# A change to a kernel

A Trainium2 kernel in raw Bass. Each change is traced through the code before it is run; then its result is given, and at the end why.

## The inputs

From the reference program:

~~~python
kernel_name = 'mk_adaln_d1_jaxref_r4_91c680'
~~~

The reference program's inputs, by name, type and shape:

~~~text
L0_attn_x: float32 [16, 512, 256]
L0_attn_Wq: float32 [512, 256]
L0_attn_Wkv_down: float32 [64, 256]
L0_attn_Wk_up: float32 [512, 64]
L0_attn_Wv_up: float32 [512, 64]
L0_attn_Wo: float32 [256, 512]
L0_ffn_Wr: float32 [256, 8]
L0_ffn_br: float32 [8]
L0_ffn_W1: float32 [8, 256, 1024]
L0_ffn_b1: float32 [8, 1024]
L0_ffn_W2: float32 [8, 1024, 256]
L0_ffn_b2: float32 [8, 256]
L0_ffn_gamma: float32 [256]
L0_ffn_beta: float32 [256]
L0_ffn_token_mask: int32 [4, 512]
L0_c: float32 [16, 256]
L0_wmod: float32 [256, 1536]
~~~

## The kernel

This version passes the check below. Parts that the changes do not touch are left out, as marked.

~~~python
import math
from contextlib import ExitStack
import concourse.bass as bass
from concourse import mybir
F32, F32R, F16 = mybir.dt.float32, mybir.dt.float32r, mybir.dt.float16
U32, I32 = mybir.dt.uint32, mybir.dt.int32
ALU, ACT, AX = mybir.AluOpType, mybir.ActivationFunctionType, mybir.AxisListType
P = 128
NB, T, D = 16, 512, 256
H, R = 8, 64
KC = D // P
TC = T // P
NT = NB * T
NCH = NT // P
E, F = 8, 1024
CAP = -(-NT * 5 // (E * 4))
BLK = 256
SPARES = BLK
EPS = 1e-5
UNITS = H * TC
BIG = 127 * P
NDIG, HALF_BITS, BASE, BY_DVE = 10, 15, 8, 4
EARLY = NB - 2
QUART = NT // 4
NBLV = CAP // BLK
def weight(d):
    return float(BASE ** (NDIG // 2 - 1 - d % (NDIG // 2)) << (HALF_BITS if d < NDIG // 2 else 0))
class Stream:
    def __init__(self, sem, per, step, base):
        self.sem, self.per, self.step, self.base = sem, per, step, base
    def done(self, ins):
        ins.then_inc(self.sem, self.step)
    def wait(self, eng, b, k):
        value = b * (self.per * self.step) + (k + 1) * self.step + self.base
        if not isinstance(value, int) or value > self.base:
            eng.wait_ge(self.sem, value)
def start(eng, streams):
    for stream in streams:
        if stream.base:
            eng.sem_inc(stream.sem, stream.base)
def snap(eng, x):
    return x if isinstance(x, int) else eng.snap(x)
class PairStream:
    def __init__(self, sem, parity):
        self.sem, self.parity = sem, parity
    def done(self, ins):
        ins.then_inc(self.sem, 16)
    def wait(self, eng, b):
        eng.wait_ge(self.sem, b * 8 + (16 - 8 * self.parity))
class TopTwo:
    STEPS, EXP_FROM, EXP_TO = 20, 7, 12
    def __init__(self, m, batches, wide, small, s_dd, s_exp):
        self.b, self.n = batches, batches.stop - batches.start
        self.logits = m["LOGITS"][:, :, batches, :]
        self.eq, self.oh1, self.oh2, self.l2 = (x.rearrange("p (q b e) -> p q b e", q=TC, e=E) for x in wide)
        self.m1, self.m2, self.i1, self.i2, self.ex, self.w1, self.w2, self.den = (x.rearrange("p (q b) -> p q b", q=TC) for x in small)
        self.rank = m["RANK8"][:, :].unsqueeze(1).unsqueeze(1).broadcast_to([P, TC, self.n, E])
        self.s_dd, self.s_exp = s_dd, s_exp
    def each(self, x):
        return x.unsqueeze(3).broadcast_to([P, TC, self.n, E])
    def exponential(self, act):
        act.wait_ge(self.s_dd, 1)
        act.activation(self.ex, self.den, ACT.Exp).then_inc(self.s_exp, 1)
    def step(self, dve, k, link):
        L, eq, oh1, oh2, l2 = self.logits, self.eq, self.oh1, self.oh2, self.l2
# ... lines 66 to 79 left out
        elif k == 7:
            link(dve.tensor_tensor(self.den, self.m2, self.m1, ALU.subtract))
            dve.sem_inc(self.s_dd, 1)
        elif k == 8:
# ... lines 84 to 90 left out
        elif k == 12:
            dve.wait_ge(self.s_exp, 1)
            link(dve.tensor_scalar(self.den, self.ex, 1.0, None, ALU.add))
        elif k == 13:
            link(dve.reciprocal(self.w1, self.den))
        elif k == 14:
            link(dve.tensor_tensor(self.w2, self.ex, self.w1, ALU.mult))
# ... lines 98 to 108 left out
    def __init__(self, eng, sem):
        self.eng, self.sem, self.n = eng, sem, 0
    def __call__(self, ins):
        ins.then_inc(self.sem, 1)
        self.n += 1
        self.eng.wait_ge(self.sem, self.n)
def hi_lo_matmul(eng, out, lhs, rhs, first=True, last=True):
    eng.matmul(out, lhs[0], rhs[0], start=first, stop=False)
    eng.matmul(out, lhs[0], rhs[1], start=False, stop=False)
    return eng.matmul(out, lhs[1], rhs[0], start=False, stop=last)
def build_program(nc, ap, out):
    top = ExitStack()
    with top:
        def sb(name, shape, dt=F32, ctx=top):
            return ctx.enter_context(nc.sbuf_tensor(name, shape, dt))
        def sem(name, ctx=top):
            return ctx.enter_context(nc.semaphore(name))
        PS = top.enter_context(nc.psum_tensor("PS", [P, 8, 512], F32))
        h2_dram = nc.dram_tensor("h2_rows", [NT + SPARES, D + E], F32).ap()
        acc_dram = nc.dram_tensor("acc_rows", [NT + SPARES, D], F32).ap()
        mod_dram = nc.dram_tensor("mod_rows", [NB, 5, D], F32).ap()
# ... lines 130 to 139 left out
            def sba(name, shape, dt=F32):
                return sb(name, shape, dt, attn)
# ... lines 142 to 147 left out
                    ("SA", [P, KC, NB], F32), ("CA1", [P, KC, NB], F32),
                    ("K2", [P, 2, T], F32R), ("Q2", [P, H, T], F32R),
                    ("V1", [P, 2, TC, R], F32), ("ONE", [P, R], F32)):
                m[k] = sba(k, shape, dt)
            m["s_xin"] = [PairStream(sem(f"xin{j}"), j) for j in range(2)]
            attention(nc, ap, m, sem, sba)
        m["GBG"], m["s_gbg"] = sb("GBG", [P, NB, D]), sem("tgbg")
        m["INFO"], m["GATEp"] = sb("INFO", [1, 3 * E + 2], I32), sb("GATEp", [P, 7])
        m["s_w1"], m["s_w2"], m["s_b"] = Stream(sem("fw1"), 1, 16, 0), Stream(sem("fw2"), 1, 16, 0), sem("fb")
        with nc.Block() as block:
            with ExitStack() as kept:
                def sbk(name, shape, dt=F32):
                    return sb(name, shape, dt, kept)
                m["IDX"] = sbk("IDX", [P, E * CAP // P], U32)
                m["W1F"], m["W2F"] = sbk("W1F", [P, KC, F]), sbk("W2F", [P, F // P, D])
                m["B1R"], m["B2"] = sbk("B1R", [E * F // P, P]), sbk("B2", [P, E, D])
                expert_tiles(m, sem, sbk)
                with ExitStack() as tiles, nc.allow_low_precision(reason="counts of at most 512 are exact in 16 bits"):
                    route(nc, ap, m, sem, lambda name, shape, dt=F32: sb(name, shape, dt, tiles), block)
                with ExitStack() as tiles:
                    experts(nc, ap, m, sem, lambda name, shape, dt=F32: sb(name, shape, dt, tiles), block)
            with ExitStack() as tiles:
                last_norm(nc, out, m, sem, lambda name, shape, dt=F32: sb(name, shape, dt, tiles), block)
def attention(nc, ap, m, sem, sb):
    PS, IDENT, X1, LOGITS = m["PS"], m["IDENT"], m["X1"], m["LOGITS"]
    AH, AL, DH, DL, GH, GL, WR, BR = (m[k] for k in ("AH", "AL", "DH", "DL", "GH", "GL", "WR", "BR"))
    x_rows = ap["L0_attn_x"].rearrange("b (c p) n -> p (b c) n", p=P)
    NHI, NLO = sb("NHI", [P, KC, T], F32R), sb("NLO", [P, KC, T], F32R)
    MODB = sb("MODB", [P, 4, D])
    K1, K2 = sb("K1", [P, 2, T], F32R), m["K2"]
    V1, ONE = m["V1"], m["ONE"]
    Q1, Q2 = sb("Q1", [P, H, T], F32R), m["Q2"]
    NMAX, MROW = sb("NMAX", [P, 2, 2 * TC]), sb("MROW", [2 * TC, P], F32R)
    PF, SF = sb("PF", [P, 2 * TC, T]), sb("SF", [P, 2, 2, T])
    SPAN = (NB - 4) * TC * D
    def late(offset, *shape, rows=P):
        size = math.prod(shape)
        assert offset + size <= SPAN
        flat = X1[0:rows, 4 * TC:NCH, :].rearrange("p c n -> p (c n)")[:, offset:offset + size]
        if len(shape) == 2:
            return flat.rearrange("p (j n) -> p j n", j=shape[0])
        return flat
    WQ, WK, WD = late(0, H, D, rows=R), late(2048, H, R, rows=R), late(2560, D, rows=R)
    C, SG, ST = late(2816, D, rows=NB), late(3072, D, rows=NB), late(3328, KC, NB)
    DIFF, DIFM = late(3360, P).bitcast(I32), late(3488, P).bitcast(I32)
    WM, WO, WV = late(3616, KC, 6 * D), late(6688, KC, H * R), late(7712, H // 2, R)
    WOT, GB, MR = late(8224, H // 2, D), late(9248, 2, D, rows=NB), late(9760, 5, D, rows=NB)
    MA = late(11040, 2, D, rows=NB)
    SIGN, COUNT, MID2 = late(11680, BASE), late(11688, BASE), late(11696, 2, BASE)
    ECOLI = late(11712, 1).bitcast(I32)
    ZERO = MODB[:, :, :].rearrange("p j n -> p (j n)")[:, 0:D + E]
    silu_ps = PS[:, 0, 0:KC * NB].rearrange("p (k b) -> p k b", k=KC)
    modt_ps = PS[:, 1, 0:4 * NB].rearrange("p (j b) -> p j b", j=4)
    wdt_ps = PS[:, 2, 0:KC * R].rearrange("p (k r) -> p k r", k=KC)
    def pair_ps(j):
        return PS[:, 3 * (j // 2), (j % 2) * D:(j % 2 + 1) * D]
    s_c, s_wmt, s_wa, s_wm, s_wo, s_gb, s_wr = (sem(x) for x in ("s_c", "s_wmt", "s_wa", "s_wm", "s_wo", "s_gb", "s_wr"))
    s_id, s_zero, s_const, s_keypad, s_pad, s_diff, s_mask = (sem(x) for x in ("s_id", "s_zero", "s_const", "s_keypad", "s_pad", "s_diff", "s_mask"))
    s_rc = sem("s_rc")
    s_pset, s_aset, s_dset, s_mr, s_out = (sem(x) for x in ("s_pset", "s_aset", "s_dset", "s_mr", "s_setout"))
    SILU_T, MODT, WDT, A_DONE, WOT_T, G_DONE, MODS = range(1, 8)
    SILU, DH_DONE, AH_DONE, WOT_DONE, GH_DONE, RAW_DONE = 1, 3, 5, 7, 9, 13
    ST_DONE, SA_DONE, DL_DONE, AL_DONE, GL_DONE = 1, 3, 5, 7, 9
    XF, RDEN = sb("XF", [P, T]), sb("RDEN", [P, T // 32])
    XH, XL = sb("XH", [P, H // 2, T], F32R), sb("XL", [P, H // 2, T], F32R)
    XN1, H2 = sb("XN1", [P, TC, D]), sb("H2", [P, TC, D])
    LTF = sb("LTF", [P, T])
    YT = sb("YT", [P, 2, D])
    NF, H2T = sb("NF", [P, KC, T]), sb("H2T", [P, TC, KC, P])
    GATE = sb("GATE", [P, 16])
    NS6, MV = sb("NS6", [P, 2 * TC, 6]), sb("MV", [P, 2 * TC, 2])
    NV, NY, NTMP, NB1 = (sb(x, [P, 2 * TC]) for x in ("NV", "NY", "NTMP", "NB1"))
    EPSC, HALF, ONE5, NEG1 = (m[x] for x in ("EPSC", "HALF", "ONE5", "NEG1"))
    n4, n1 = TC * EARLY * E, TC * EARLY
    flat = [x[:, :, :].rearrange("p k n -> p (k n)") for x in (NF, XN1)]
    s_top = sem("s_top")
    early = TopTwo(m, slice(0, EARLY), [x[:, j * n4:(j + 1) * n4] for x in flat for j in range(2)],
                   [LTF[:, j * n1:(j + 1) * n1] for j in range(8)], sem("s_topd"), sem("s_tope"))
    TOP_AT, TOP_EXP = [(NB - 1, 12 + k) for k in range(20)], (NB - 1, 21)
    streams = []
    def S(name, per, step=1, base=1):
        streams.append(Stream(sem(name), per, step, base))
        return streams[-1]
    s_st, s_mx = S("st", UNITS), S("mx", UNITS)
    s_pv, s_den, s_sum = S("pv", TC * (H // 2)), S("den", H // 2), S("sum", (TC - 1) * H)
    s_mt, s_q, s_proj, s_n1t, s_lat, s_vt, s_h2t, s_lg = (
        S("mt", H // 2), S("q", 4), S("proj", TC), S("n1t", KC), S("lat", 1), S("vt", 1), S("h2t", TC), S("lg", 1))
    s_exp, s_qhi, s_latc, s_v, s_nf = S("exp", UNITS), S("qhi", 16), S("latc", 3), S("vv", 1), S("nf", KC)
    s_xn1, s_xn2, s_h2c, s_xhi, s_mrow = S("xn1", TC), S("xn2", TC), S("h2c", TC), S("xhi", H // 2), S("mrow", H // 2)
    s_mred, s_x, s_qlo, s_nhi, s_klo = S("mred", UNITS), S("x", 4 * (H // 2)), S("qlo", 8), S("nhi", KC), S("klo", 1)
    s_y, s_x1, s_lgc = S("y", TC), S("x1", TC), S("lgc", 1)
    s_xlo = S("xlo", H // 2)
    NORM_OPS = 9
    s_stat = [S("stat1", 2 * TC), S("stat2", 2 * TC)]
    s_norm = S("norm", NORM_OPS)
    FINAL_OPS = 6
    s_fnorm = [sem(f"fnorm{j}") for j in range(2)]
    s_hmul, s_hadd, s_gbb, s_nlo = S("hmul", TC), S("hadd", TC), S("gbb", TC), S("nlo", KC)
    s_xin = m["s_xin"]
    s_modin = [PairStream(sem(f"modin{j}"), j) for j in range(2)]
    s_mdma, m["s_h2out"] = S("mdma", H // 2, 16), S("h2out", 2, 16)
    s_h2out = m["s_h2out"]
    def st_bank(n):
        return PS[:, n % 2, :]
    def mx_bank(n):
        return PS[:, 2 + n % 2, :]
    def num_bank(p):
        return PS[:, 4 + p % 2, :]
    def split(u):
        return u // (2 * TC), u % 2, u % (2 * TC) // 2
    def values_read(eng, b, u):
        p, odd, c = split(u)
        s_pv.wait(eng, b, TC * p + c)
        s_sum.wait(eng, b, 2 * (TC - 1) * p + 2 * max(c - 1, 0) + odd)
    def due(slots, b, n):
        return [(c, b - at // UNITS) for c, at in enumerate(slots) if at % UNITS == n and exists(b - at // UNITS)]
    def scale_of(b):
        return b + 2
    AHEAD, PV_AT, ADD_LAG, DIV_AT, XH_AT, NORM_AT, MOD_AT, OUT_AT = 13, 4, 2, 12, 16, 19, 41, 63
    STAT_AT, XN1_AT, XN2_AT, H2_AT, GBB_AT = (2, 6, 6, 9), (2, 2, 4, 5), (50, 51, 52, 53), (52, 55, 57, 59), (58, 62, 71, 72)
    AT = {("mrow", 1): 4, ("mrow", 2): 12, ("mrow", 3): 20, ("mrow", 0): -4, ("den", 0): 12, ("den", 1): 20, ("den", 2): 28,
          ("den", 3): 36, ("q", 0): -17, ("q", 1): -10, ("q", 2): -2, ("q", 3): 6, ("n1t", 0): -23, ("n1t", 1): -22,
          ("lat", 0): -18, ("vt", 0): -15, ("proj", 0): 42, ("proj", 1): 45, ("proj", 2): 47, ("proj", 3): 48, ("h2t", 0): 58,
          ("h2t", 1): 58, ("h2t", 2): 61, ("h2t", 3): 64, ("lg", 0): 66}
    JOBS = {n: [(kind, idx, -(at // UNITS)) for (kind, idx), at in AT.items() if at % UNITS == n] for n in range(UNITS)}
    ORDER = [j for n in range(UNITS) for j in JOBS.get(n, [])]
    LAG = {"mrow": 0, "proj": 1, "q": 3, "n1t": 1, "lat": 0, "vt": 1, "lg": 2, "h2t": 2, "den": 0}
    banks, free = {}, [-1, -1]
    for job in ORDER:
        n = AT[job[0], job[1]] % UNITS
        banks[job] = min((0, 1), key=lambda x: free[x])
        free[banks[job]] = n + LAG[job[0]] + 1
    ACTS = {"q": [((0,), 0), ((1,), 0)], "mrow": [((0,), 0)], "lat": [((0,), 0)], "vt": [((0,), 1)], "n1t": [((0,), 0)], "h2t": [((0,), 0)]}
    FREED = {"mrow": (s_mrow, 1, 0), "proj": (s_y, 1, 0), "q": (s_qlo, 2, 1), "n1t": (s_nf, 1, 0), "lat": (s_klo, 1, 0),
             "vt": (s_v, 1, 0), "h2t": (s_h2c, 1, 0), "lg": (s_lgc, 1, 0), "den": (s_x, 4, 0)}
    DENS = {job[1]: job for job in ORDER if job[0] == "den"}
    def at_slot(job):
        return next(n for n, jobs in JOBS.items() if job in jobs)
    def exists(b):
        return not isinstance(b, int) or 0 <= b < NB
    def job_bank(job):
        return PS[:, 6 + banks[job], :]
    def final(b):
        return isinstance(b, int) and b == NB - 1
    final_den, FINAL_PROJ = mx_bank(0), (0, 1, 3, 4)
    s_hmul2, s_hadd2 = sem("hmul2"), sem("hadd2")
    def proj_bank(b, job):
        return PS[:, FINAL_PROJ[job[1]], :] if final(b) else job_bank(job)
    def wait_job_bank(eng, b, job):
        at = ORDER.index(job) - 1
        while True:
            kind, idx, off = ORDER[at % len(ORDER)]
            bb = b + at // len(ORDER) + off
            if isinstance(bb, int) and bb < 0 and at < -len(ORDER):
                return
            if banks[kind, idx, off] == banks[job] and exists(bb):
                stream, each, last = FREED[kind]
                stream.wait(eng, bb, idx * each + last)
                return
            at -= 1
    def unit(b, n):
        return b + n // UNITS, n % UNITS
    def batches(eng, body, first=3, looped=NB - 6):
        only = bass.OrderedEngineSet([eng.engine])
        for b in range(-2, first):
            body(b, b % 2)
        with nc.Fori(0, looped // 2, engines=only, hint_back_edge=True) as i:
            for j in range(2):
                body(i * 2 + (first + j), (first + j) % 2)
        for b in range(first + looped, NB + 2):
            body(b, b % 2)
    with nc.Block() as block:
        @block.sync
        def _(sp):
            def load_x(b, par, row):
                sp.dma_start(X1[:, bass.ds(row, TC), :], x_rows[:, bass.ds(row, TC), :]
                             ).then_inc(s_xin[par].sem, 16)
            sp.dma_start(C, ap["L0_c"]).then_inc(s_c, 16)
            m["s_xin"][0].done(sp.dma_start(X1[:, 0:TC, :], x_rows[:, 0:TC, :]))
            wmod = ap["L0_wmod"].rearrange("(k p) n -> p k n", p=P)
            sp.dma_start(WM[:, :, 0:2 * D], wmod[:, :, 0:2 * D]).then_inc(s_wmt, 16)
            sp.dma_start(WD, ap["L0_attn_Wkv_down"]).then_inc(s_wa, 16)
            sp.dma_start(WQ, ap["L0_attn_Wq"].rearrange("(h d) n -> d h n", h=H)).then_inc(s_wa, 16)
            sp.dma_start(WK, ap["L0_attn_Wk_up"].rearrange("(h d) n -> d h n", h=H)).then_inc(s_wa, 16)
            sp.dma_start(WO, ap["L0_attn_Wo"].rearrange("(k p) n -> p k n", p=P)).then_inc(s_wo, 16)
            sp.dma_start(WV, ap["L0_attn_Wv_up"].rearrange("(j p) n -> p j n", p=P)).then_inc(s_wo, 16)
            sp.dma_start(WM[:, :, 2 * D:6 * D], wmod[:, :, 2 * D:6 * D]).then_inc(s_wm, 16)
            m["s_xin"][1].done(sp.dma_start(X1[:, TC:2 * TC, :], x_rows[:, TC:2 * TC, :]))
            for j, name in enumerate(("L0_ffn_gamma", "L0_ffn_beta")):
                sp.dma_start(GB[:, j, :], ap[name].partition_broadcast(NB)).then_inc(s_gb, 16)
            sp.dma_start(WR[:, :, :], ap["L0_ffn_Wr"].rearrange("(k p) n -> p k n", p=P)).then_inc(s_wr, 16)
            sp.dma_start(BR[:, :], ap["L0_ffn_br"].partition_broadcast(P)).then_inc(s_wr, 16)
            sp.wait_ge(s_zero, 1)
            for row in range(NT, NT + SPARES, P):
                sp.dma_start(m["h2_dram"][row:row + P, :], ZERO).then_inc(s_out, 16)
                sp.dma_start(m["acc_dram"][row:row + P, :], ZERO[:, 0:D]).then_inc(s_out, 16)
            def body(b, par):
                if not (isinstance(b, int) and b == -2) and exists(b + 3):
                    row = snap(sp, (b + 3) * TC)
                    s_stat[0].wait(sp, b + 1, 2 * TC - 1)
                    load_x(b + 3, 1 - par, row)
                for n in range(UNITS):
                    at = (b, n) if isinstance(b, int) else None
                    if at == (-1, 29):
                        sp.wait_ge(s_pad, 1)
                    if at == (0, 22):
                        sp.wait_ge(s_mr, 1)
                        sp.dma_start(m["mod_dram"], MR).then_inc(s_out, 16)
                    if at == (1, MOD_AT % UNITS):
                        sp.wait_ge(s_out, 16 + 32 * (SPARES // P))
                    if n % 8 == 5:
                        tb, p = unit(b, n + 3)
                        p = p // 8
                        if exists(tb):
                            s_mrow.wait(sp, tb, p)
                            s_mdma.done(sp.dma_start(Q2[R:R + 1, 2 * p:2 * p + 2, :].rearrange("r h n -> r (h n)").bitcast(F32),
                                                     MROW[:, :].bitcast(F32)))
                    for _, pb in due((MOD_AT,), b, n):
                        row = snap(sp, pb)
                        s_gbb.wait(sp, pb - 1, TC - 1)
                        sp.dma_start(MODB[:, :, :], m["mod_dram"][bass.ds(row, 1), 0:4, :].rearrange("a j n -> (a j) n").partition_broadcast(P)
                                     ).then_inc(s_modin[(par - MOD_AT // UNITS) % 2].sem, 16)
            batches(sp, body)
        @block.gpsimd
        def _(pool):
            pool.memset(IDENT[:, :], 0.0).then_inc(s_id, 1)
            pool.wait_ge(s_id, 1)
            pool.affine_select(out=IDENT[:, :], in_=IDENT[:, :], compare_op=ALU.not_equal, fill=1.0, base=0,
                               pattern=[[-1, P]], channel_multiplier=1).then_inc(s_id, 1)
            start(pool, streams)
            for name, value in (("EPSC", EPS), ("HALF", -0.5), ("ONE5", 1.5), ("NEG1", -1.0)):
                pool.memset(m[name][:, :], value).then_inc(s_const, 1)
            pool.memset(ONE[:, :], 1.0).then_inc(s_const, 1)
            pool.memset(ZERO, 0.0).then_inc(s_zero, 1)
            pool.iota(DIFF, pattern=[[1, P]], base=P, channel_multiplier=-1).then_inc(s_diff, 1)
            pool.wait_ge(s_const, 5)
            pool.wait_ge(s_zero, 1)
            pool.wait_ge(s_diff, 1)
            def norm_scale(b):
                new, old = exists(b + 2), exists(b - 1)
                if not (new or old):
                    return
                if final(b - 1):
                    for j in range(2):
                        cols = slice(TC + 2 * j, TC + 2 * j + 2)
                        s_stat[1].wait(pool, b - 1, TC * j + TC - 1)
                        if j == 0:
                            s_xn2.wait(pool, b - 2, TC - 1)
                        pool.tensor_tensor(NV[:, cols], MV[:, cols, 1], EPSC[:, cols], ALU.add).then_inc(s_fnorm[j], 1)
                        pool.wait_ge(s_fnorm[j], 1)
                        pool.tensor_tensor(NY[:, cols], NV[:, cols], HALF[:, cols], ALU.pow).then_inc(s_fnorm[j], 1)
                    return
                cols, k, st = slice(0 if new else TC, 2 * TC if old else TC), scale_of(b), s_norm
# ... lines 401 to 428 left out
            def add_up(b, u):
                p, odd, c = split(u)
                if c == 0 or final(b) and p == H // 2 - 1:
                    return
                total, tile = SF[:, p % 2, odd, :], PF[:, u % 8, :]
                s_exp.wait(pool, b, u)
                if c == 1:
                    s_den.wait(pool, b, p - 2)
                    s_sum.done(pool.tensor_tensor(total, PF[:, u % 8 - 2, :], tile, ALU.add))
                else:
                    s_sum.wait(pool, b, 2 * (TC - 1) * p + 2 * (c - 2) + odd)
                    s_sum.done(pool.tensor_tensor(total, total, tile, ALU.add))
            def routing_constants():
                n = [0]
                def link(ins):
                    ins.then_inc(s_rc, 1)
                    n[0] += 1
                    pool.wait_ge(s_rc, n[0])
                f32 = dict(allow_small_or_imprecise_dtypes=True)
                RANK8, IOT, SPARE, TOK1, NEED, NBLEV = (m[x] for x in ("RANK8", "IOT", "SPARE", "TOK1", "NEED", "NBLEV"))
                LEVEL, STEP, MOVE = (m[x] for x in ("LEVEL", "STEP", "MOVE"))
# ... lines 450 to 482 left out
            def body(b, par):
                for n in range(UNITS):
# ... lines 485 to 493 left out
                    if n == NORM_AT:
                        norm_scale(b)
                    for job in [x for x in ORDER if x[0] == "n1t" and (at_slot(x) + LAG["n1t"]) % UNITS == n]:
                        idx, jb = job[1], b + job[2]
                        if exists(jb):
# ... lines 499 to 519 left out
            def add_beta(pb, c):
                x = X1[:, bass.ds(pb * TC + c, 1), :].rearrange("p c n -> p (c n)")
                s_gbb.done(pool.tensor_tensor(x, x, MODB[:, 3, :], ALU.add))
# ... lines 523 to 527 left out
        def _(act):
# ... lines 529 to 534 left out
            def body(b, par):
                for n in range(UNITS):
# ... lines 537 to 559 left out
                    if exists(tb):
                        s_st.wait(act, tb, u)
                        values_read(act, tb, u - 8)
                        s_exp.done(act.activation(PF[:, u % 8, :], st_bank(u), ACT.Exp))
                    for job, odds in [(job, odds) for job in ORDER for odds, lag in ACTS.get(job[0], ()) if (at_slot(job) + lag) % UNITS == n]:
                        kind, idx, off = job
                        off -= (at_slot(job) + ACTS[kind][odds[0]][1]) // UNITS
                        jb = b + off
                        if not exists(jb):
                            continue
                        bank = job_bank(job)
                        jp = (par + off) % 2
                        if kind == "mrow":
                            s_mt.wait(act, jb, idx)
                            s_mdma.wait(act, jb, idx - 1)
                            s_mrow.done(act.activation(MROW[:, :], bank[0:2 * TC, 0:P], ACT.Copy))
                        elif kind == "q":
                            s_q.wait(act, jb, idx)
                            s_st.wait(act, jb - 1, 8 * idx + 7)
                            for odd in odds:
                                for half in range(2):
                                    s_qhi.done(act.activation(Q1[half * R:(half + 1) * R, 2 * idx + odd, :],
                                                              bank[odd * R:(odd + 1) * R, :], ACT.Copy))
                        elif kind == "lat":
                            s_lat.wait(act, jb, 0)
                            s_st.wait(act, jb - 2, UNITS - 1)
# ... lines 586 to 589 left out
                            s_latc.done(act.activation(K2[0:R, jp, :], K1[0:R, jp, :].bitcast(F32), ACT.Copy))
                        elif kind == "vt":
                            s_vt.wait(act, jb, 0)
                            s_pv.wait(act, jb - 2, TC * (H // 2) - 1)
                            s_v.done(act.activation(V1[:, jp, :, :],
                                                      bank.rearrange("p (c r) -> p c r", c=TC)[:, :, 0:R], ACT.Copy))
                        elif kind == "n1t":
                            s_n1t.wait(act, jb, idx)
                            s_nlo.wait(act, jb - 1, idx)
                            s_nf.done(act.activation(NF[:, idx, :], bank, ACT.Identity,
                                                     bias=m["SA"][:, idx, bass.ds(jb, 1)], scale=m["CA1"][:, idx, bass.ds(jb, 1)]))
                        elif kind == "h2t":
                            s_h2t.wait(act, jb, idx)
                            s_lg.wait(act, jb - 1, 0)
# ... lines 604 to 636 left out
        def _(dve):
            def gate(which, c):
                dve.memset(GATE[:, which * 8 + c:which * 8 + c + 1], 0.0)
# ... lines 640 to 656 left out
            def final_scale(j):
                cols, done = slice(TC + 2 * j, TC + 2 * j + 2), s_fnorm[j]
                v, y, t, nmr, mean = NV[:, cols], NY[:, cols], NTMP[:, cols], NB1[:, cols], MV[:, cols, 0]
                dve.wait_ge(done, 2)
                dve.tensor_tensor(t, y, y, ALU.mult).then_inc(done, 1)
                dve.wait_ge(done, 3)
                dve.scalar_tensor_tensor(out=t, in0=t, scalar=-0.5, in1=v, op0=ALU.mult, op1=ALU.mult).then_inc(done, 1)
                dve.wait_ge(done, 4)
                dve.scalar_tensor_tensor(out=y, in0=t, scalar=1.5, in1=y, op0=ALU.add, op1=ALU.mult).then_inc(done, 1)
                dve.wait_ge(done, 5)
                dve.scalar_tensor_tensor(out=nmr, in0=mean, scalar=-1.0, in1=y, op0=ALU.mult, op1=ALU.mult).then_inc(done, 1)
            def normalise(b, n, place):
# ... lines 669 to 672 left out
                if (part, place) == (0, 1):
                    s_den.wait(dve, xb, p)
                    s_xhi.wait(dve, xb, p - 1)
                    s_xlo.wait(dve, xb, p - 1)
                    den = final_den if final(xb) and p == H // 2 - 1 else job_bank(DENS[p])
                    s_x.done(dve.transpose(XF[:, :], den))
                elif (part, place) == (1, 0):
                    s_x.wait(dve, xb, 4 * p)
# ... lines 681 to 688 left out
            def finish(b, n):
                p = H // 2 - 1
                if n + UNITS == XH_AT + 8 * p + 1:
                    s_xhi.wait(dve, b, p)
                    s_proj.wait(dve, b - 1, TC - 1)
                    s_xlo.done(dve.tensor_tensor(XL[:, p, :], XF[:, :], XH[:, p, :].bitcast(F32), ALU.subtract))
                for c in range(1, TC, 2):
                    if n + UNITS == H2_AT[c]:
                        s_xn2.wait(dve, b, c)
                        dve.tensor_tensor(H2[:, c, :], H2[:, c, :], MODB[:, 1, :], ALU.mult).then_inc(s_hmul2, 1)
                        dve.wait_ge(s_hmul2, c // 2 + 1)
                        dve.tensor_tensor(H2[:, c, :], H2[:, c, :], MODB[:, 2, :], ALU.add).then_inc(s_hadd2, 1)
# ... lines 701 to 705 left out
            def low_keys():
                dve.wait_ge(s_aset, DH_DONE)
                for j in range(2):
                    chain(dve.tensor_tensor(DL[:, :, j * R:(j + 1) * R], wdt_ps, DH[:, :, j * R:(j + 1) * R].bitcast(F32), ALU.subtract))
            def low_queries():
                dve.wait_ge(s_aset, AH_DONE)
                for k in range(KC):
                    chain(dve.scalar_tensor_tensor(out=AL[:, k, :], in0=PS[:, 4 + k, :], scalar=float(R) ** -0.5,
                                                   in1=AH[:, k, :].bitcast(F32), op0=ALU.mult, op1=ALU.subtract))
            def low_outputs():
                dve.wait_ge(s_aset, GH_DONE)
                for j in range(2):
                    chain(dve.tensor_tensor(GL[:, 2 * j:2 * j + 2, :], PS[:, 3 * j, :].rearrange("p (j n) -> p j n", j=2),
                                            GH[:, 2 * j:2 * j + 2, :].bitcast(F32), ALU.subtract))
            def gate_sign(j):
                sign, g = MA[:, j, :], MR[:, 4 * j, :]
                chain(dve.tensor_scalar(sign, g, 0.0, 2.0, ALU.is_ge, ALU.mult))
                chain(dve.tensor_scalar(sign, sign, -1.0, None, ALU.add))
            def gate_size(j):
                sign, g = MA[:, j, :], MR[:, 4 * j, :]
                chain(dve.tensor_tensor(g, g, sign, ALU.mult))
                chain(dve.scalar_tensor_tensor(out=g, in0=g, scalar=0.25, in1=sign, op0=ALU.max, op1=ALU.mult))
            def last_rows():
                chain(dve.tensor_tensor(MR[:, 3, :], MR[:, 4, :], GB[:, 1, :], ALU.mult))
                dve.tensor_tensor(MR[:, 4, :], MR[:, 4, :], GB[:, 0, :], ALU.mult).then_inc(s_mr, 1)
            def same_expert():
                dve.wait_ge(s_diff, 1)
                mask(dve.tensor_scalar(DIFM, DIFF, E - 1, None, ALU.bitwise_and))
                mask(dve.tensor_scalar(m["SAME"][:, :], DIFM, 0.0, None, ALU.is_equal))
                mask(dve.scalar_tensor_tensor(out=m["LOWER"][:, :], in0=DIFF, scalar=float(P), in1=m["SAME"][:, :],
                                              op0=ALU.is_gt, op1=ALU.mult))
                dve.wait_ge(s_rc, 2)
                mask(dve.tensor_scalar(ECOLI, ECOLI, E - 1, None, ALU.bitwise_and))
                mask(dve.tensor_scalar(m["ECOL"][:, :], ECOLI, float(CAP), float(-1 - BIG), ALU.mult, ALU.add))
            def body(b, par):
                pb, pp, nb = b - 1, 1 - par, b + 2
                for n in range(UNITS):
# ... lines 743 to 780 left out
                    for job in [x for x in ORDER if (at_slot(x) + LAG[x[0]]) % UNITS == n]:
# ... lines 782 to 787 left out
                        if kind == "q":
                            for odd in range(2):
                                s_qhi.wait(dve, jb, 4 * idx + 2 * odd + 1)
                                h = 2 * idx + odd
                                s_qlo.done(dve.tensor_tensor(Q2[0:R, h, :], bank[odd * R:(odd + 1) * R, :],
                                                             Q1[odd * R:(odd + 1) * R, h, :].bitcast(F32), ALU.subtract))
                        elif kind == "proj":
                            s_modin[jp].wait(dve, jb)
                            s_proj.wait(dve, jb, idx)
# ... lines 797 to 803 left out
                            if final(jb) and idx == TC - 1:
                                for j in range(2):
                                    final_scale(j)
                        elif kind == "n1t":
                            s_nf.wait(dve, jb, idx)
                            s_q.wait(dve, jb - 1, 3)
                            s_nhi.done(dve.tensor_copy(NHI[:, idx, :], NF[:, idx, :]))
                        elif kind == "lat":
                            s_latc.wait(dve, jb, 1)
                            s_klo.done(dve.tensor_tensor(K1[R:P, jp, :], bank[R:P, :], K1[0:R, jp, :].bitcast(F32), ALU.subtract))
                        elif kind == "lg":
                            s_lg.wait(dve, jb, idx)
                            s_lgc.done(dve.tensor_tensor(
# ... lines 817 to 832 left out
        def _(pe):
            def project(b, job, pairs):
                rows = slice(job[1] * P, (job[1] + 1) * P)
                for p in pairs:
                    last = hi_lo_matmul(pe, proj_bank(b, job)[:, 0:D], (XH[:, p, rows], XL[:, p, rows]),
                                        (GH[:, p, :], GL[:, p, :]), p == 0, p == H // 2 - 1)
                return last
# ... lines 840 to 858 left out
            def modulation(j):
                for k in range(KC):
                    last = pe.matmul(PS[0:NB, 1 - j, :], ST[:, k, :], WM[:, k, 2 * (j + 1) * D:2 * (j + 2) * D],
                                     start=(k == 0), stop=(k == KC - 1))
                return last
            def output_rows():
                pe.wait_ge(s_wo, 32)
                pe.wait_ge(s_dset, SA_DONE)
                for j in range(H // 2):
                    for k in range(KC):
                        last = pe.transpose(pair_ps(j)[:, k * P:(k + 1) * P], WO[:, k, j * P:(j + 1) * P], IDENT[:, :])
                last.then_inc(s_pset, 1)
            def value_outputs():
                pe.wait_ge(s_aset, WOT_DONE)
                for j in range(H // 2):
                    for odd in range(2):
                        rows = slice(odd * R, (odd + 1) * R)
                        last = pe.matmul(pair_ps(j)[rows, :], WV[rows, j, :], WOT[rows, j, :], start=True, stop=True)
                last.then_inc(s_pset, 1)
            def body(b, par):
                for n in range(UNITS):
# ... lines 880 to 897 left out
                    if at == (1, 0):
                        pe.wait_ge(s_wr, 32)
                    if final(b - 1) and n == AT["den", 3] % UNITS:
                        s_xhi.wait(pe, b - 1, 2)
                        s_xlo.wait(pe, b - 1, 2)
                        s_x.wait(pe, b - 1, 4 * 2 + 3)
                        s_exp.wait(pe, b - 1, UNITS - 1)
                        for job in [x for x in ORDER if x[0] == "proj"]:
                            project(b - 1, job, range(H // 2 - 1))
                    tb, u = unit(b, n + 1)
# ... lines 908 to 926 left out
                    for job in JOBS.get(n, []):
                        kind, idx, off = job
                        jb = b + off
                        if not exists(jb) or kind == "den":
                            continue
                        wait_job_bank(pe, b, job)
                        bank = job_bank(job)
                        jp = (par + off) % 2
                        if kind == "mrow":
                            s_mred.wait(pe, jb, 8 * idx + 7)
                            s_mt.done(pe.transpose(bank[0:2 * TC, 0:P], NMAX[:, idx % 2, :], IDENT[:, :]))
                        elif kind == "q":
# ... lines 939 to 944 left out
                            s_q.done(last)
                        elif kind == "lat":
                            s_nhi.wait(pe, jb, KC - 1)
                            s_nlo.wait(pe, jb, KC - 1)
# ... lines 949 to 951 left out
                            s_lat.done(last)
                        elif kind == "vt":
                            s_latc.wait(pe, jb, 2)
                            for c in range(TC):
                                last = pe.transpose(bank[:, c * P:(c + 1) * P], LTF[:, c * P:(c + 1) * P], IDENT[:, :])
                            s_vt.done(last)
                        elif kind == "n1t":
                            s_xn1.wait(pe, jb, TC - 1)
                            for c in range(TC):
                                last = pe.transpose(bank[:, c * P:(c + 1) * P], XN1[:, c, idx * P:(idx + 1) * P], IDENT[:, :])
                            s_n1t.done(last)
                        elif kind == "proj":
                            s_xhi.wait(pe, jb, 3)
                            s_xlo.wait(pe, jb, 3)
                            s_proj.done(project(jb, job, range(H // 2 - 1 if final(jb) else 0, H // 2)))
                        elif kind == "h2t":
                            if final(jb) and idx % 2:
                                pe.wait_ge(s_hadd2, idx // 2 + 1)
# ... lines 970 to 973 left out
                            s_h2t.done(last)
                        elif kind == "lg":
                            if not final(jb):
                                s_h2c.wait(pe, jb, TC - 1)
# ... lines 978 to 984 left out
                    if n % 4 == PV_AT % 4:
# ... lines 986 to 1006 left out
                        for job in JOBS.get(n, []):
                            kind, p, off = job
                            if kind == "den" and exists(b + off) and not (final(b + off) and p == H // 2 - 1):
                                wait_job_bank(pe, b, job)
                                for odd in range(2):
# ... lines 1012 to 1016 left out
def weight_rows(ap):
    return (ap["L0_ffn_W1"].rearrange("e (k p) f -> p (e k) f", p=P),
            ap["L0_ffn_W2"].rearrange("e (f p) n -> p (e f) n", p=P))
def route(nc, ap, m, sem, sb, block):
    PS, IDENT, LOGITS = m["PS"], m["IDENT"], m["LOGITS"]
    NS = NCH // TC
    SLOTC = E * CAP // P
    RING = 8
    STEPS = 2 * NCH // RING
    FAR = 4.0 * NT
    BUSY = 16
# ... lines 1028 to 1030 left out
    HI, LO, LOW, SGN, EQT, RANK, SEL, SCAN, DST, ZT = (
        sb(x, [P, T]) for x in ("HI", "LO", "LOW", "SGN", "EQT", "RANK", "SEL", "SCAN", "DST", "ZT"))
    SAME, LOWER, ONES, BEFORE = m["SAME"], m["LOWER"], sb("ONES", [P, P]), sb("BEFORE", [P, P])
    RANK8, IOT, SPARE, TOK1, ECOL, PIDX, LOW8 = (m[x] for x in ("RANK8", "IOT", "SPARE", "TOK1", "ECOL", "PIDX", "LOW8"))
    LEVEL, STEP, MOVE, NEED, NBLEV = (m[x] for x in ("LEVEL", "STEP", "MOVE", "NEED", "NBLEV"))
    CAND, CNTS, NEXTC = sb("CAND", [P, 2, BASE]), sb("CNTS", [P, BASE - 1], F16), sb("NEXTC", [P, BASE])
    PASS, DIG = sb("PASS", [P, BASE - 1]), sb("DIG", [P, 1])
    CNT, EXACT = sb("CNT", [P, 8]), sb("EXACT", [P, 4], F16)
    D12 = sb("D12", [P, 2, NCH])
    DI, AI, BI = (sb(x, [P, 2, NCH], U32) for x in ("DI", "AI", "BI"))
    AF, BF = sb("AF", [P, 2, NCH], F16), sb("BF", [P, 2, NCH], F16)
    with ExitStack() as digits:
        BITS = digits.enter_context(nc.sbuf_tensor("BITS", [P, 2, T], U32))
        JUNK = [digits.enter_context(nc.sbuf_tensor(f"JUNK{j}", [P, T], F32)) for j in range(BASE - 1)]
    RINGS = 3
    OB, OE, OA = (sb(x, [P, RINGS, w, RING], F16) for x, w in (("OB", P), ("OE", SLOTC), ("OA", SLOTC)))
    NUMB, TOK16 = sb("NUMB", [P, P, RING], F16), sb("TOK16", [P, 2 * NCH], F16)
    sb("SPACE", [P, T + 64])
    ZP = sb("ZP", [P, P], F16)
    LW, LP, LBASE = sb("LW", [P, 2, SLOTC]), sb("LP", [P, 2, SLOTC]), sb("LBASE", [P, 2, SLOTC])
    TOTAL, OVER, PRIOR, FIRSTB, BLOCKS, LASTB = (
        sb(x, [P, w]) for x, w in (("TOTAL", 1), ("OVER", NBLV), ("PRIOR", NBLV), ("FIRSTB", 1), ("BLOCKS", 1), ("LASTB", 1)))
    ASG = sb("ASG", [P, 2], F16)[:, 0:1]
    JUNKB, PICK, TABLE = sb("JUNKB", [P, NBLV]), sb("PICK", [P, E]), sb("TABLE", [P, 3 * E + 2])
# ... lines 1055 to 1059 left out
    ZEROS, BEFORE_AT, POOL_CONSTS = 3, 5, 7
# ... lines 1061 to 1069 left out
    def by_expert(x):
        return x.unsqueeze(2).broadcast_to([P, NCH, E])
# ... lines 1072 to 1105 left out
        def blocks(d):
            if d == 1:
                act.wait_ge(s_nbt, 1)
                act.activation(TOTAL[:, :], asg_ps, ACT.Copy).then_inc(s_nba, 1)
            if d == 2:
                act.wait_ge(s_nbt, 2)
                act.activation(PRIOR[:, :], prior_ps, ACT.Copy, accum_out=FIRSTB[:, :]).then_inc(s_nba, 1)
                act.activation(JUNKB[:, :], OVER[:, :], ACT.Copy, accum_out=BLOCKS[:, :]).then_inc(s_nba, 1)
# ... lines 1114 to 1194 left out
        def link(ins):
            ins.then_inc(s_dve, 1)
            n[0] += 1
            dve.wait_ge(s_dve, n[0])
# ... lines 1199 to 1261 left out
        def to_integers(j):
            link(dve.tensor_scalar(DI[:, j, :], D12[:, j, :], float(BIG), None, ALU.add))
        def to_places(j):
            dve.tensor_scalar(AI[:, j, :], DI[:, j, :], 7, None, ALU.logical_shift_right).then_inc(s_dv, 1)
            dve.tensor_scalar(BI[:, j, :], DI[:, j, :], P - 1, None, ALU.bitwise_and).then_inc(s_dv, 1)
        def to_floats(j):
            dve.wait_ge(s_dv, 4 * j + 2)
            dve.tensor_copy(AF[:, j, :], AI[:, j, :]).then_inc(s_dv, 1)
            dve.tensor_copy(BF[:, j, :], BI[:, j, :]).then_inc(s_dv, 1)
            dve.wait_ge(s_dv, 4 * j + 4)
# ... lines 1272 to 1310 left out
def expert_tiles(m, sem, sb):
    streams = []
    def S(name, per, step=1, base=1):
        streams.append(Stream(sem(name), per, step, base))
        return streams[-1]
    FC, BT = F // P, BLK // P
# ... lines 1317 to 1331 left out
def half_of_inner(j):
    return slice(j * (F // 2), (j + 1) * (F // 2))
def high_weights_1(act, m, a):
    m["s_w1"].wait(act, a, 0)
    for j in range(2):
        cols = half_of_inner(j)
        m["xs"]["w1h"].done(act.activation(m["W1H"][:, :, cols], m["W1F"][:, :, cols], ACT.Copy))
def high_weights_2(act, m, a):
    m["s_w2"].wait(act, a, 0)
    m["xs"]["w2h"].done(act.activation(m["W2H"][:, :, :], m["W2F"][:, :, :], ACT.Copy))
def low_weights_1(dve, m, a, j):
    cols = half_of_inner(j)
    m["xs"]["w1h"].wait(dve, a, j)
    m["xs"]["w1l"].done(dve.tensor_tensor(m["W1L"][:, :, cols], m["W1F"][:, :, cols], m["W1H"][:, :, cols].bitcast(F32), ALU.subtract))
def scatter(pool, m):
    for t in range(BLK // P):
        off = bass.IndirectOffsetOnAxis(ap=m["TOKS"][:, t:t + 1], axis=0)
        m["xs"]["sc"].done(pool.indirect_dma_start(out=m["acc_dram"], out_offset=off, in_=m["YS"][:, t, :], in_offset=None,
                                                   compute_op=ALU.add))
def first_scatter(pool, m):
    start(pool, m["xstreams"])
    s_init = m["s_init"]
    for k in ("TOKP", "TOKG", "TOKS", "TOKN"):
        pool.iota(m[k][:, :].bitcast(I32), pattern=[[P, BLK // P]], base=NT, channel_multiplier=1).then_inc(s_init, 1)
    pool.memset(m["YS"][:, :, :], 0.0).then_inc(s_init, 1)
    pool.memset(m["GATEp"][:, :], 0.0).then_inc(s_init, 1)
    pool.memset(m["NOUGHT"][:, :], 0).then_inc(s_init, 1)
    pool.wait_ge(s_init, 7)
    scatter(pool, m)
def experts(nc, ap, m, sem, sb, block):
    PS, IDENT, IDX, INFO = m["PS"], m["IDENT"], m["IDX"], m["INFO"]
    FC, BT = F // P, BLK // P
    MAXB, LEAD = CAP // BLK, 3
    GATES_USED = 6
# ... lines 1366 to 1369 left out
    XG = sb("XG", [P, BT, D + E])
    TOKN, TOKG, TOKP, TOKS, NOUGHT, YS, GATE = (m[x] for x in ("TOKN", "TOKG", "TOKP", "TOKS", "NOUGHT", "YS", "GATEp"))
    XTH, XTL = sb("XTH", [P, KC, BLK], F32R), sb("XTL", [P, KC, BLK], F32R)
    HF, HH, HL = sb("HF", [P, 4, BLK]), sb("HH", [P, 4, BLK], F32R), sb("HL", [P, 4, BLK], F32R)
    YB, GATES, NEXT = sb("YB", [P, BT, D]), sb("GATES", [P, BT]), sb("NEXT", [P, BT])
    HELD = sb("HELD", [P, 1])
# ... lines 1376 to 1382 left out
    def h_bank(f):
        return PS[:, 1 + f % 4, 0:BLK]
    def y_bank(t):
        return PS[:, 5 + t, 0:D]
    def actives(eng):
        return eng.value_load(INFO[0:1, 3 * E:3 * E + 1], min_val=1, max_val=E)
    def each(eng, first, middle, last):
        with eng.Fori(0, actives(eng)) as a:
            e = eng.value_load(INFO[0:1, bass.ds(a, 1)], min_val=0, max_val=E - 1)
            more = eng.value_load(INFO[0:1, bass.ds(a + E, 1)], min_val=1, max_val=MAXB - 1)
            g0 = eng.value_load(INFO[0:1, bass.ds(a + 2 * E, 1)], min_val=0, max_val=E * MAXB)
            if first is not None:
                first(e, a, g0)
            with eng.Fori(0, more) as k:
                middle(e, a, g0 + k, k)
            last(e, a, g0 + more, more)
    @block.sync
    def _(sp):
        w1, w2 = weight_rows(ap)
        nact = actives(sp)
        sp.wait_ge(s_gx.sem, 2 * 16 * BT)
        with sp.Fori(0, nact) as a:
            e = sp.value_load(INFO[0:1, bass.ds(a + 1, 1)], min_val=0, max_val=E - 1)
            k_row, f_row = sp.snap(e * KC), sp.snap(e * FC)
            s_w1l.wait(sp, a, 1)
            s_w1.done(sp.dma_start(W1F[:, :, :], w1[:, bass.ds(k_row, KC), :]))
            s_w2l.wait(sp, a, 0)
            s_w2.done(sp.dma_start(W2F[:, :, :], w2[:, bass.ds(f_row, FC), :]))
    @block.gpsimd
    def _(pool):
        def gate(j):
            return pool.tensor_tensor(GATE[:, j:j + 1], GATE[:, GATES_USED:], GATE[:, GATES_USED:], ALU.add)
        def shift(g):
            s_sc.wait(pool, g, BT - 1)
            s_tok.done(pool.tensor_tensor(TOKS[:, :], TOKP[:, :], NOUGHT[:, :], ALU.add))
            s_tok.wait(pool, g, 1)
            s_tok.done(pool.tensor_tensor(TOKP[:, :], TOKG[:, :], NOUGHT[:, :], ALU.add))
            s_tok.wait(pool, g, 2)
            s_tok.done(pool.tensor_tensor(TOKG[:, :], TOKN[:, :], NOUGHT[:, :], ALU.add))
            s_tok.wait(pool, g, 3)
# ... lines 1423 to 1453 left out
        def block(e, a, g, k):
            act.activation(DUMMY[:, 1:2], IDENT[:, 0:1], ACT.Gelu)
            for f in range(FC):
                s_m1.wait(act, g, f)
                s_hl.wait(act, g, f - 4)
                s_gelu.done(act.activation(HF[:, f % 4, :], h_bank(f), ACT.Gelu, bias=B1[:, bass.ds(e * FC + f, 1)]))
# ... lines 1460 to 1462 left out
        def last(e, a, g, k):
            block(e, a, g, k)
            high_weights_1(act, m, a + 1)
            s_m2.wait(act, g, FC - 1)
            act.activation(DUMMY[:, 0:1], IDENT[:, 0:1], ACT.Copy)
            high_weights_2(act, m, a + 1)
# ... lines 1469 to 1471 left out
        def split_tokens(g):
            s_t.wait(dve, g, 0)
            s_m1.wait(dve, g, -1)
            for c in range(KC):
                s_xh.done(dve.tensor_copy(XTH[:, c, :], xt[:, c, :]))
                s_xh.wait(dve, g, c)
                s_xl.done(dve.tensor_tensor(XTL[:, c, :], xt[:, c, :], XTH[:, c, :].bitcast(F32), ALU.subtract))
        def next_gates(e, g):
            s_gx.wait(dve, g, 0)
            s_gcopy.wait(dve, g, -1)
            dve.memset(HELD[:, :], 0.0)
            s_gate.done(dve.tensor_copy(NEXT[:, :].unsqueeze(2), XG[:, :, bass.ds(e + D, 1)]))
        def expert(e, a, g):
            next_gates(e, g)
            split_tokens(g)
            low_weights_1(dve, m, a, 1)
            s_w2h.wait(dve, a, 0)
            s_w2l.done(dve.tensor_tensor(W2L[:, :, :], W2F[:, :, :], W2H[:, :, :].bitcast(F32), ALU.subtract))
# ... lines 1490 to 1520 left out
        def transposes(g):
            s_gx.wait(pe, g, 0)
            s_xl.wait(pe, g, -1)
            for c in range(KC):
                for t in range(BT):
                    last = pe.transpose(xt_bank[:, c * BLK + t * P:c * BLK + (t + 1) * P], XG[:, t, c * P:(c + 1) * P], IDENT[:, :])
            s_t.done(last)
        def mm1(g, f):
            s_gelu.wait(pe, g, f - 4)
            cols = slice(f * P, (f + 1) * P)
            for c in range(KC):
                if f == 0:
                    s_xl.wait(pe, g, c)
                last = hi_lo_matmul(pe, h_bank(f), (W1H[:, c, cols], W1L[:, c, cols]),
                                    (XTH[:, c, :], XTL[:, c, :]), c == 0, c == KC - 1)
            s_m1.done(last)
        def mm2(a, g, f):
            if f == 0:
                s_w2l.wait(pe, a, 0)
                s_y.wait(pe, g, -1)
            s_hl.wait(pe, g, f)
            for t in range(BT):
                rows = slice(t * P, (t + 1) * P)
                last = hi_lo_matmul(pe, y_bank(t), (HH[:, f % 4, rows], HL[:, f % 4, rows]),
                                    (W2H[:, f, :], W2L[:, f, :]), f == 0, f == FC - 1)
            s_m2.done(last)
        def expert(e, a, g):
            transposes(g)
            s_w1l.wait(pe, a, 0)
            for f in range(LEAD):
                mm1(g, f)
# ... lines 1552 to 1568 left out
def last_norm(nc, out, m, sem, sb, block):
    X1, PS, GBG, s_gbg = m["X1"], m["PS"], m["GBG"], m["s_gbg"]
    GROUPS = (2, 4, 4, 4, 2)
    FIRST = [sum(GROUPS[:j]) * TC for j in range(len(GROUPS) + 1)]
    STEPS, VAR_DONE, PAIRS, BANKS = 13, 8, NCH // 2, 7
    A = sb("A", [P, NCH, D])
    S6 = sb("S6", [P, NCH, 6])
    VAR, DEL, Y, NMR = (sb(x, [P, NCH]) for x in ("VAR", "DELt", "Yr", "NMR"))
    TMP, ODD, DEL2, SUM, Y2 = (PS[:, BANKS, j * NCH:(j + 1) * NCH] for j in range(5))
    GATE, ROOT = sb("GATEt", [P, NB]), sb("ROOTt", [P, NCH])
# ... lines 1579 to 1582 left out
    def batch(tile, b):
        return tile[:, b * TC:(b + 1) * TC, :]
    def pair_bank(q):
        return PS[:, q % BANKS, :]
# ... lines 1587 to 1602 left out
        def stats(c):
            if c < TC:
                dve.wait_ge(s_first[c], 16)
            if c % TC == 0:
                if c:
                    dve.wait_ge(s_in[c // TC], 16)
                dve.memset(GATE[:, c // TC:c // TC + 1], 0.0).then_inc(s_gate, 1)
            dve.bn_stats(S6[:, c, :], A[:, c, :]).then_inc(s_stat, 1)
# ... lines 1611 to 1614 left out
            def made(i):
                dve.wait_ge(s_step, STEPS * j + i + 1)
# ... lines 1617 to 1653 left out
        def scale(q):
            dve.wait_ge(s_xn, 2 * q + 2)
            dve.tensor_tensor(A[:, 2 * q:2 * q + 2, :], pair_bank(q).rearrange("p (c n) -> p c n", c=2),
                              GBG[:, 2 * q // TC:2 * q // TC + 1, :].broadcast_to([P, 2, D]), ALU.mult).then_inc(s_mul, 1)
# ... lines 1658 to 1681 left out
        def root(j):
            cols = slice(FIRST[j], FIRST[j + 1])
            act.wait_ge(s_step, STEPS * j + VAR_DONE)
            act.activation(ROOT[:, cols], VAR[:, cols], ACT.Sqrt).then_inc(s_root, 1)
# ... lines 1686 to 1696 left out
    def _(pool):
        for q in range(PAIRS):
            pool.wait_ge(s_mul, q + 1)
            x = X1[:, 2 * q:2 * q + 2, :]
            pool.tensor_tensor(x, x, A[:, 2 * q:2 * q + 2, :], ALU.add).then_inc(s_add, 1)
def kernel(**inputs):
# ... lines 1703 to 1707 left out
    for name, value in inputs.items():
        arrays[f"in_{name}"] = np.ascontiguousarray(value)
        aps[name] = nc.dram_tensor(f"in_{name}", arrays[f"in_{name}"].shape, mybir.dt.from_np(arrays[f"in_{name}"].dtype),
                                   kind="ExternalInput").ap()
    out = nc.dram_tensor("out_x", (NB, T, D), F32, kind="ExternalOutput").ap()
# ... lines 1713 to 1715 left out
~~~

## The check

Each version is built for the chip and then run in the instruction-level simulator with its race detector on. The run must end, and the outputs must be finite and agree with the reference within bounds. A version can fail by a data race, a semaphore race, a deadlock, NaN or inf, wrong values, a read of memory that it has not written, or a refusal by the build. The simulator fills memory that was never written with NaN and refuses most reads of bytes that still belong to an earlier tile.

## Change 1, to the kernel above

~~~diff
--- before.py
+++ after.py
@@ -267,8 +267,8 @@
     STAT_AT, XN1_AT, XN2_AT, H2_AT, GBB_AT = (2, 6, 6, 9), (2, 2, 4, 5), (50, 51, 52, 53), (52, 55, 57, 59), (58, 62, 71, 72)
     AT = {("mrow", 1): 4, ("mrow", 2): 12, ("mrow", 3): 20, ("mrow", 0): -4, ("den", 0): 12, ("den", 1): 20, ("den", 2): 28,
           ("den", 3): 36, ("q", 0): -17, ("q", 1): -10, ("q", 2): -2, ("q", 3): 6, ("n1t", 0): -23, ("n1t", 1): -22,
-          ("lat", 0): -18, ("vt", 0): -15, ("proj", 0): 42, ("proj", 1): 45, ("proj", 2): 47, ("proj", 3): 48, ("h2t", 0): 58,
-          ("h2t", 1): 58, ("h2t", 2): 61, ("h2t", 3): 64, ("lg", 0): 66}
+          ("lat", 0): -18, ("vt", 0): -15, ("proj", 0): 42, ("proj", 1): 45, ("proj", 2): 47, ("proj", 3): 48, ("h2t", 0): 60,
+          ("h2t", 1): 60, ("h2t", 2): 64, ("h2t", 3): 64, ("lg", 0): 66}
     JOBS = {n: [(kind, idx, -(at // UNITS)) for (kind, idx), at in AT.items() if at % UNITS == n] for n in range(UNITS)}
     ORDER = [j for n in range(UNITS) for j in JOBS.get(n, [])]
     LAG = {"mrow": 0, "proj": 1, "q": 3, "n1t": 1, "lat": 0, "vt": 1, "lg": 2, "h2t": 2, "den": 0}
~~~

### Trace

1. The only hunk edits `AT`. `("h2t", 0)` and `("h2t", 1)` move from 58 to 60, `("h2t", 2)` moves from 61 to 64, and `("h2t", 3)` stays at 64. This touches `JOBS`, `ORDER`, `banks` (PSUM banks 6 and 7), and, through `wait_job_bank`, the waits on `s_x`, `s_qlo`, `s_mrow`, `s_h2c` and `s_lgc`.

2. `UNITS` = 8*4 = 32.
- h2t0 and h2t1 move from slot 26 to slot 28, offset -1.
- h2t2 moves from slot 29, offset -1, to slot 0, offset -2, where h2t3 already sits.
- Slot 28 already holds mrow0 (-4, offset +1) and den2 (28, offset 0).
- `JOBS` follows the key order of `AT`, so slot 28 becomes [mrow0, den2, h2t0, h2t1] and slot 0 becomes [h2t2, h2t3].

3. The bank allocation is run by hand with free = [-1,-1].
- Slot 0: h2t2 takes bank 0 (free 3), h2t3 takes bank 1 (3).
- Slot 2: lg takes 0 (5).
- Slot 4: mrow1 takes 1 (5), den3 takes 0 (5).
- Slot 6: q3 takes 0 (10).
- Slot 9: n1t0 takes 1 (11).
- Slot 10: n1t1 takes 0 (12), proj0 takes 1 (12).
- Slot 12: mrow2 takes 0, den0 takes 1 (13,13).
- Slot 13: proj1 takes 0 (15). Slot 14: lat takes 1 (15).
- Slot 15: q0 takes 0 (19), proj2 takes 1 (17).
- Slot 16: proj3 takes 1 (18). Slot 17: vt takes 1 (19).
- Slot 20: mrow3 takes 0, den1 takes 1 (21,21).
- Slot 22: q1 takes 0 (26).
- Slot 28: mrow0 takes 1 (29), den2 takes 0 (29), h2t0 ties and takes 0 (31), h2t1 takes 1 (31).
- Slot 30: q2 takes 0 (34).

4. Does the tensor engine issue slot 28 in `ORDER` order? The first loop says `if not exists(jb) or kind == "den": continue`. The den jobs are issued by a second `for job in JOBS.get(n, [])` under `if n % 4 == PV_AT % 4`, which comes after the first loop; 28 % 4 = 0. The stream in slot 28 is therefore mrow0, h2t0, h2t1, then den2, while `ORDER` puts den2 before h2t0. The two orders disagree.

5. What does h2t0 wait for? At b = 1, jb = 0 exists. `wait_job_bank(pe, 1, job)` starts at `ORDER.index(job) - 1`, which is den2, in the same bank 0, with bb = 1 + 0 + 0 = 1. `FREED["den"]` is `(s_x, 4, 0)`, so the call is `s_x.wait(pe, 1, 8)`. With per 16, step 1 and base 1 the value is 16 + 9 + 1 = 26.

6. Who raises `s_x` to 26? Batch 0 gives 16, and p = 0 and 1 of batch 1 give 8; with the base that is 25. The next increment is `s_x.done(dve.transpose(XF[:, :], den))` for p = 2, placed after `s_den.wait(dve, xb, p)` and reading `job_bank(DENS[2])`. The den2 matmuls are in the tensor engine's second loop, behind the blocked wait in program order. The exact lines that signal `s_den` for den2 are left out (1012 to 1016), but they lie inside that second loop. The final batch's hoisted projection code cannot help, since batch 1 is not final.

7. Could the earlier order have hidden this? The old slot 28 was [mrow0, den2]. Slots 4, 12 and 20 also list mrow before den. Every den came last in its slot, so skipping it and issuing it later kept `ORDER` true. The old h2t jobs in slots 26 and 29 shared no slot with a den. The change is the first to put a non-den job behind a den in one slot.

8. Does anything stop earlier? At b = 0, h2t0 has jb = -1 and is skipped. For q2 at b = 0, slot 30, the scan skips the absent h2t0 and waits for den2 of batch 0, issued in slot 28 already; that closes. In slot 0 of b = 1, h2t2 and h2t3 have jb = -1 and issue nothing. For mrow1 in slot 4 the previous bank 1 user that exists is mrow0 of the preceding slot 28, already issued.

9. A further place: h2t2 in slot 0 takes bank 0 after q2 (slot 30, lag 3, so the vector engine releases it in slot 1). The tensor engine would wait for a later vector slot. Whether that also closes a loop depends on the left-out lines 743 to 780, and it is first reached at b = 2, after step 5's wait.

10. The waits still serialise reuse of banks 6 and 7, so no overlap is exposed before the stop. The tensor engine at b = 1, slot 28 waits for `s_x` 26, the vector engine waits for den2, and den2 is behind the tensor engine's own wait. This is certain on every schedule, so the forecast is a deadlock.

Verdict before the run: it deadlocks (chance of passing: 3 in 100).

### Result

The version deadlocked.

~~~text
DeadlockException: Deadlock detected!
simulate(): machine quiescent with 7 timeline(s) still parked — deadlock:
  Core 0: PE waits for DVE, DVE waits for PE.
  The program has branches, so an instruction said to be still to come may never run.
  Core 0: PE is stuck at I-7369 (EventSemaphore, just before kernel.py:973): x (Sem149) is 25 and must be >= 26. DVE I-4796 (StreamTranspose, kernel.py:678) would add 1, but comes 1 instruction after I-4795, where DVE is stuck; 103 more instructions would add to it.
  Core 0: DVE is stuck at I-4795 (EventSemaphore, just before kernel.py:678): den (Sem128) is 7 and must be >= 8. PE I-7390 (Matmult, kernel.py:1013) would add 1, but comes 13 instructions after I-7369, where PE is stuck; 25 more instructions would add to it.
  Core 0: SP is stuck at I-103 (DMACopy, kernel.py:363): mrow (Sem147) is 10 and must be >= 11. ACT I-2339 (Activation, kernel.py:575) would add 1, but comes 35 instructions after I-2278, where ACT is stuck; 22 more instructions would add to it.
  Core 0: PL is stuck at I-686 (EventSemaphore, just before kernel.py:440): exp (Sem138) is 63 and must be >= 64. ACT I-2284 (Activation, kernel.py:563) would add 1, but comes 3 instructions after I-2278, where ACT is stuck; 193 more instructions would add to it.
  Core 0: ACT is stuck at I-2278 (Activation, kernel.py:604): h2t (Sem136) is 1 and must be >= 2. PE I-7371 (Matmult, kernel.py:973) would add 1, but comes 2 instructions after I-7369, where PE is stuck; 31 more instructions would add to it.
~~~

## Trying a fix

Steps 4 to 6 found it: PE's `x` 25 of 26 and DVE's `den` 7 of 8 are den2 of batch 1. A repair must list den last per slot. Step 9 suspects `("h2t", 2)` at 64: its bank still holds q2, so 61 returns.

~~~diff
--- before.py
+++ after.py
@@ -269,6 +269,6 @@
           ("den", 3): 36, ("q", 0): -17, ("q", 1): -10, ("q", 2): -2, ("q", 3): 6, ("n1t", 0): -23, ("n1t", 1): -22,
           ("lat", 0): -18, ("vt", 0): -15, ("proj", 0): 42, ("proj", 1): 45, ("proj", 2): 47, ("proj", 3): 48, ("h2t", 0): 60,
-          ("h2t", 1): 60, ("h2t", 2): 64, ("h2t", 3): 64, ("lg", 0): 66}
-    JOBS = {n: [(kind, idx, -(at // UNITS)) for (kind, idx), at in AT.items() if at % UNITS == n] for n in range(UNITS)}
+          ("h2t", 1): 60, ("h2t", 2): 61, ("h2t", 3): 64, ("lg", 0): 66}
+    JOBS = {n: [(kind, idx, -(at // UNITS)) for (kind, idx), at in sorted(AT.items(), key=lambda x: x[0][0] == "den") if at % UNITS == n] for n in range(UNITS)}
     ORDER = [j for n in range(UNITS) for j in JOBS.get(n, [])]
     LAG = {"mrow": 0, "proj": 1, "q": 3, "n1t": 1, "lat": 0, "vt": 1, "lg": 2, "h2t": 2, "den": 0}
~~~

Slot 28 becomes mrow0, h2t0, h2t1, den2, matching issue order. Banks are 1, 0, 1, 0; h2t2 takes 0 and q2 takes 1, so slots 29 to 22 keep the passing allocation. New waits need ACT's slot 28 copies: h2t1 on mrow0, den2 on h2t0. The message shows ACT already past mrow0 and waiting for h2t0's matmuls. The left-out `s_h2c` signal, likely on that activation, is the remaining risk. Chance of passing: 88 in 100.

The patched version passed the check.

The run confirms that listing den2 behind h2t0 and h2t1 breaks the loop (not run on a chip). It cures the fault. "A repair must list den last per slot" is too strong: moving h2t0 and h2t1 back out of slot 28 would also make the two orders agree. The new waits that need ACT's slot 28 copies also include q2 on h2t1, in bank 1. The move of `("h2t", 2)` is given up on step 9's guess at left-out lines; neither of the patch's two edits was run alone.

## Why change 1 failed

`wait_job_bank` is right only where `ORDER` is the order in which the tensor engine issues the jobs of a bank. Two loops over `JOBS` make that order, and until the change den was listed last wherever it shared a slot.

A chip would hang too (not run): PE's wait precedes, in program order, the matmuls it depends on, and the Trainium skill's page on debugging hangs lists unsatisfiable semaphore waits as a cause.

The trace in hindsight. Steps 4 to 6 decided it. The counts, the den2 transpose and b = 1 match the message, and the bank table of step 3 recounts the same. Step 6 leaned on left-out lines for the exact `s_den` signal; the message confirms it with PE I-7390.

Step 9's doubt is not settled by the runs shown: the first stopped before that wait, and the patched version puts h2t2 back in slot 29, q2 in bank 1 and h2t3 in bank 0, so the wait is gone.

One clause of step 10, that the waits still serialise reuse of banks 6 and 7, is false as a general statement. From b = 1 on, h2t0 is issued before den2 in bank 0, but den2 looks back in `ORDER` to q1 and q2 looks back to h2t0, so neither would wait for the job issued last in that bank. The run stopped before this could show, and in the patched version den2 looks back to h2t0.

To carry over. When a schedule table is retimed and a bank wait looks back through its order, compare that order with the real issue order in every slot where jobs now meet, especially for a kind issued by a separate later loop.
